# A change to a kernel

A Trainium2 kernel in raw Bass. Each change is traced through the code before it is run; then its result is given, and at the end why.

## The inputs

From the reference program:

~~~python
kernel_name = 'mk_gnn_resnorm_d4_gnn_r16_31a1ea'
~~~

The reference program's inputs, by name, type and shape:

~~~text
x: float32 [3125, 64]
src: int32 [103125]
dst: int32 [103125]
edge_attr_16: float32 [103125, 16]
edge_type_16: int32 [103125]
edge_type_4: int32 [103125]
edge_weight1: float32 [103125, 1]
L0_gnn_We: float32 [16, 64]
L0_gnn_be: float32 [64]
L0_gnn_W1: float32 [64, 64]
L0_gnn_b1: float32 [64]
L0_gnn_W2: float32 [64, 64]
L0_gnn_b2: float32 [64]
L1_gnn_We1: float32 [64, 128]
L1_gnn_as_e1: float32 [8, 16]
L1_gnn_ad_e1: float32 [8, 16]
L1_gnn_b_e1: float32 [128]
L1_gnn_bn1_g: float32 [128]
L1_gnn_bn1_b: float32 [128]
L1_gnn_We2: float32 [128, 256]
L1_gnn_as_e2: float32 [8, 32]
L1_gnn_ad_e2: float32 [8, 32]
L1_gnn_b_e2: float32 [32]
L1_gnn_Wd1: float32 [32, 128]
L1_gnn_as_d1: float32 [8, 16]
L1_gnn_ad_d1: float32 [8, 16]
L1_gnn_b_d1: float32 [128]
L1_gnn_bn2_g: float32 [128]
L1_gnn_bn2_b: float32 [128]
L1_gnn_Wd2: float32 [128, 512]
L1_gnn_as_d2: float32 [8, 64]
L1_gnn_ad_d2: float32 [8, 64]
L1_gnn_b_d2: float32 [64]
L2_gnn_W: float32 [4, 64, 64]
L2_gnn_b: float32 [4, 64]
L2_gnn_w_ih: float32 [192, 64]
L2_gnn_w_hh: float32 [192, 64]
L2_gnn_b_ih: float32 [192]
L2_gnn_b_hh: float32 [192]
L3_gnn_weight: float32 [16, 64, 64]
~~~

## The kernel

This version passes the check below. Parts that the changes do not touch are left out, as marked.

~~~python
from contextlib import ExitStack
import concourse.bass as bass
from concourse import mybir
ALU = mybir.AluOpType
ACT = mybir.ActivationFunctionType
AX = mybir.AxisListType.X
F32 = mybir.dt.float32
I32 = mybir.dt.int32
N, E, D = 3125, 103125, 64
NB = 25
NP = NB * 128
ACW = NP + 128
NT = 806
NTP = 812
SP, SL = 116, 896
K = 13
NG = NT // K
BIG = 1.0e30
CH = [(c, min(512, N - c)) for c in range(0, N, 512)]
CHP = [(c, min(512, NP - c)) for c in range(0, NP, 512)]
class Engine:
    def __init__(self, eng, sem):
        self.e, self.sem, self.n, self.seen = eng, sem, 0, {}
    def wait(self, *tokens):
        for t in tokens:
            if t is None:
                continue
            s, v = t
            if self.seen.get(s.name, 0) < v:
                self.seen[s.name] = v
                self.e.wait_ge(s, v)
    def did(self, ins):
        self.n += 1
        ins.then_inc(self.sem, 1)
        return (self.sem, self.n)
    @property
    def last(self):
        return (self.sem, self.n) if self.n else None
def build(nc, I, out):
    with ExitStack() as ctx:
        ctx.enter_context(nc.allow_non_contiguous_dma(reason="bias columns"))
        def sb(name, shape, dt=F32):
            return ctx.enter_context(nc.sbuf_tensor(name, shape, dt))
        def sem(name):
            return ctx.enter_context(nc.semaphore(name))
        V = Engine(nc.vector, sem("s_dve"))
        A = Engine(nc.scalar, sem("s_act"))
        T = Engine(nc.tensor, sem("s_pe"))
        G = Engine(nc.gpsimd, sem("s_pool"))
        S = Engine(nc.sync, sem("s_sync"))
        ps = [ctx.enter_context(nc.psum_tensor(f"ps{i}", [128, 512], F32)) for i in range(8)]
        bank = [None] * 8
        nsem = [0]
        class Dma:
            def __init__(self, name):
                nsem[0] += 1
                self.sem, self.n = sem(f"d_{name}"), 0
            def start(self, q, dst, src, after=()):
                q.wait(*after)
                q.e.dma_start(dst, src).then_inc(self.sem, 16)
                self.n += 16
                return self.all
            @property
            def all(self):
                return (self.sem, self.n)
        def dram(name, shape, dt=F32):
            return nc.dram_tensor(name, shape, dt).ap()
        ident = sb("ident", [128, 128])
        iota = sb("iota", [128, 128])
        ones = sb("ones", [1, 128])
        srcT = sb("srcT_s", [128, NT], I32)
        dstT = sb("dstT_s", [128, NT], I32)
        rel = sb("rel", [128, NT])
        ns = sb("ns", [SP, SL])
        ne = sb("ne", [SP, SL])
        first = sb("first", [SP, 1], I32)
        start = sb("start", [128, NB], I32)
        xn = sb("xn", [128, NB, D])
        pool = sb("pool", [128, NP + 1600 + 17200])
        xT = pool[:, 0:NP]
        wl = pool[:, NP:NP + 1600]
        arena = pool[:, NP + 1600:NP + 18800]
        ACC = sb("ACC", [128, 8 * SL + 8 * NTP])
        acc4 = ACC[:, 0:4 * ACW].rearrange("p (i n) -> p i n", i=4)
        acc = acc4[:, 0, :]
        accD = sb("accD", [8, ACW])
        wsT = sb("wsT", [128, NTP])
        sdn = sb("sdn", [128, NB, 8])
        idx4 = acc4[:, 1, 0:NT].bitcast(I32)
        idx16 = acc4[:, 1, NT:2 * NT].bitcast(I32)
        ew = acc4[:, 1, 2 * NT:3 * NT]
        R = 8 * K
        trow = sb("trow_s", [8, 3, NT])
        cst = sb("cst_s", [128, 1216])
        hmask, kmask = cst[0:R, 0:8], cst[0:R, 8:8 + K]
        hmT = cst[0:8, 32:32 + R]
        hx = {16: cst[0:8, 160:288], 32: cst[0:8, 288:544], 64: cst[0:8, 544:1056]}
        sel = {32: cst[:, 1056:1088], 64: cst[:, 1088:1152]}
        small = sb("small", [128, 256])
        dl = Dma("lists")
        for dst_, src_ in ((srcT, "srcT"), (dstT, "dstT"), (cst, "cst")):
            dl.start(S, dst_[:, :], I[src_][:, :])
        dstS = arena[0:SP, 0:SL + 2].bitcast(I32)
        dl.start(S, dstS, I["dstS"][:, :])
        dl.start(S, xn[:, :, :], I["x"].rearrange("(b p) f -> p b f", p=128))
        dl.start(S, xT[0:D, :], I["xT"][:, :])
        G.did(nc.gpsimd.memset(ident[:, :], 0.0))
        G.did(nc.gpsimd.iota(iota[:, :], [[1, 128]], base=0, channel_multiplier=0,
                             allow_small_or_imprecise_dtypes=True))
        G.wait(G.last)
        G.did(nc.gpsimd.affine_select(out=ident[:, :], in_=ident[:, :], compare_op=ALU.not_equal, fill=1.0,
                                      base=0, pattern=[[-1, 128]], channel_multiplier=1))
        t_const = G.last
        V.did(nc.vector.memset(ones[:, :], 1.0))
        V.did(nc.vector.memset(ACC[:, :], 0.0))
        t_ones = V.last
        V.wait(dl.all)
        V.did(nc.vector.tensor_copy(first[:, :], dstS[:, 1:2]))
        V.did(nc.vector.tensor_tensor(out=ns[:, :], in0=dstS[:, 1:SL + 1], in1=dstS[:, 0:SL], op=ALU.is_equal))
        V.did(nc.vector.tensor_tensor(out=ne[:, :], in0=dstS[:, 1:SL + 1], in1=dstS[:, 2:SL + 2], op=ALU.is_equal))
        V.did(nc.vector.tensor_scalar(dstT[:, :], dstT[:, :], 0.0, float(N), ALU.max, ALU.min))
        V.wait(V.last)
        brow = arena[0:1, 2000:2000 + NT]
        V.did(nc.vector.tensor_copy(brow, dstT[0:1, :]))
        t = V.last
        T.wait(t, t_ones)
        for i, (a, b) in enumerate(((0, 403), (403, NT))):
            T.did(nc.tensor.matmul(ps[i][:, 0:b - a], ones[0:1, 0:128], brow[:, a:b], start=True, stop=True))
        V.wait(T.last)
        for i, (a, b) in enumerate(((0, 403), (403, NT))):
            V.did(nc.vector.tensor_tensor(out=rel[:, a:b], in0=dstT[:, a:b], in1=ps[i][:, 0:b - a],
                                          op=ALU.subtract))
        V.wait(V.last)
        bank[0] = bank[1] = V.last
        edge_d = dram("edge_d", (SP * SL, 8))
        dz = Dma("zero")
        dz.start(S, edge_d.rearrange("(p j) h -> p (j h)", p=128), ACC[:, 8 * SL:8 * SL + NTP * 8],
                 after=(V.last,))
        cfl = sb("cfl", [SP, 2])
        V.did(nc.vector.tensor_reduce(out=cfl[:, 0:1], in_=ns[:, :], axis=AX, op=ALU.min))
        V.did(nc.vector.tensor_reduce(out=cfl[:, 1:2], in_=ne[:, :], axis=AX, op=ALU.min))
        frow = sb("frow", [8, 2, SP])
        cb = arena[0:SP, 3000:3016]
        V.wait(V.last)
        for k in range(2):
            V.did(nc.vector.tensor_copy(cb[:, 8 * k:8 * k + 8], cfl[:, k:k + 1].to_broadcast([SP, 8])))
        T.wait(V.last, t_const)
        for k in range(2):
            T.did(nc.tensor.transpose(ps[2][0:8, SP * k:SP * (k + 1)], cb[:, 8 * k:8 * k + 8], ident[0:SP, 0:SP]))
        V.wait(T.last)
        V.did(nc.vector.tensor_copy(frow[:, 0:2, :].rearrange("h a p -> h (a p)"), ps[2][0:8, 0:2 * SP]))
        bank[2] = V.last
        def windows(g):
            s0 = g * K // 4 * 4
            n = min(16, NT - s0)
            _, vals = nc.values_load_multi_w_load_instructions(
                dstT[0:1, s0:s0 + n], engines=[mybir.EngineType.DVE], min_val=0, max_val=N,
                skip_runtime_bounds_check_because="dstT is clamped to 0..N when it is loaded")
            return vals[g * K - s0:g * K - s0 + K]
        def rv(x):
            return x[:, ::-1]
        def scan(dst, src, back, init):
            V.wait(V.last)
            if back:
                V.did(nc.vector.tensor_tensor_scan(out=rv(dst), data0=rv(ne[:, :]), data1=rv(src), initial=init,
                                                   op0=ALU.mult, op1=ALU.add))
            else:
                V.did(nc.vector.tensor_tensor_scan(out=dst, data0=ns[:, :], data1=src, initial=init,
                                                   op0=ALU.mult, op1=ALU.add))
        def carry(ends, back):
            er, cr = small[0:1, 0:SP], small[0:1, SP:2 * SP]
            res, cmp_ = small[0:SP, 240:241], small[0:SP, 248:249]
            V.wait(V.last)
            V.did(nc.vector.tensor_copy(cmp_, ends))
            T.wait(V.last, bank[5], bank[6])
            T.did(nc.tensor.transpose(ps[5][0:1, 0:SP], cmp_, ident[0:SP, 0:SP]))
            V.wait(T.last)
            V.did(nc.vector.tensor_copy(er, ps[5][0:1, 0:SP]))
            V.did(nc.vector.memset(cr[:, SP - 1:SP] if back else cr[:, 0:1], 0.0))
            V.wait(V.last)
            if back:
                V.did(nc.vector.tensor_tensor_scan(out=rv(cr[:, 0:SP - 1]), data0=rv(frow[0:1, 1, 1:SP]),
                                                   data1=rv(er[:, 1:SP]), initial=0.0, op0=ALU.mult, op1=ALU.add))
            else:
                V.did(nc.vector.tensor_tensor_scan(out=cr[:, 1:SP], data0=frow[0:1, 0, 0:SP - 1],
                                                   data1=er[:, 0:SP - 1], initial=0.0, op0=ALU.mult, op1=ALU.add))
# ... lines 187 to 192 left out
        def reduce_back(src, a, b):
            scan(a, src, False, 0.0)
            scan(a, src, False, carry(a[:, SL - 1:SL], False))
            V.wait(V.last)
            V.did(nc.vector.tensor_tensor(out=b, in0=a, in1=ne[:, :], op=ALU.mult))
            V.wait(V.last)
            V.did(nc.vector.tensor_tensor(out=a, in0=a, in1=b, op=ALU.subtract))
            scan(b, a, True, 0.0)
            scan(b, a, True, carry(b[:, 0:1], True))
        ws = arena[0:SP, 8000:8000 + SL]
        srcS = arena[0:SP, 4000:4000 + SL].bitcast(I32)
        dsf = Dma("srcS")
        dsf.start(S, srcS, I["srcS"][:, :])
        sf, sa_, sb_ = (arena[0:SP, 5000 + SL * j:5000 + SL * (j + 1)]
                        for j in range(3))
        V.wait(dsf.all, V.last)
        V.did(nc.vector.tensor_tensor(out=sf, in0=srcS, in1=dstS[:, 1:SL + 1], op=ALU.is_equal))
        V.wait(V.last)
# ... lines 211 to 216 left out
        V.did(nc.vector.tensor_tensor(out=ws, in0=sb_, in1=sf, op=ALU.mult))
# ... lines 218 to 220 left out
        for c0, m in ((0, 4), (4, 3)):
# ... lines 222 to 228 left out
            bank[k] = V.last
        drow = Dma("trow")
        ti = trow[:, :, :].bitcast(I32)
        drow.start(S, ti.rearrange("h a t -> h (a t)"), I["trow"].rearrange("a t -> (a t)").partition_broadcast(8))
        cont, whole = trow[:, 0, :], trow[:, 1, :]
        V.wait(drow.all)
        V.did(nc.vector.tensor_tensor(out=whole, in0=ti[:, 0, :], in1=ti[:, 1, :], op=ALU.is_equal))
        V.wait(V.last)
        V.did(nc.vector.tensor_tensor(out=cont, in0=ti[:, 0, :], in1=ti[:, 2, :], op=ALU.is_equal))
# ... lines 238 to 240 left out
        def to_T(dst):
            for b0 in range(0, NB, 4):
                nb = min(4, NB - b0)
                k = (b0 // 4) % 4
                T.wait(V.last, t_const, bank[k])
                for b in range(b0, b0 + nb):
                    T.did(nc.tensor.transpose(ps[k][0:D, 128 * (b - b0):128 * (b - b0) + 128], xn[:, b, :],
                                              ident[:, :]))
                V.wait(T.last, bank[k])
                V.did(nc.vector.tensor_copy(dst[0:D, 128 * b0:128 * (b0 + nb)], ps[k][0:D, 0:128 * nb]))
                bank[k] = V.last
        def layernorm():
            sq = arena[:, 0:NB * D].rearrange("p (b f) -> p b f", f=D)
            mu, var, rs = small[:, 0:NB], small[:, 32:32 + NB], small[:, 64:64 + NB]
            def br(a):
                return a.unsqueeze(2).to_broadcast([128, NB, D])
            V.wait(V.last)
            V.did(nc.vector.tensor_reduce(out=mu, in_=xn[:, :, :], axis=AX, op=ALU.add))
# ... lines 259 to 274 left out
        def add_transposed(src):
            for b0 in range(0, NB, 8):
                nb = min(8, NB - b0)
                k = (b0 // 8) % 4
                T.wait(V.last, t_const, bank[k])
                for b in range(b0, b0 + nb):
                    T.did(nc.tensor.transpose(ps[k][:, D * (b - b0):D * (b - b0) + D], src[0:D, 128 * b:128 * b + 128],
                                              ident[0:D, 0:D]))
                V.wait(T.last)
                V.did(nc.vector.tensor_tensor(out=xn[:, b0:b0 + nb, :], in0=xn[:, b0:b0 + nb, :],
                                              in1=ps[k][:, 0:D * nb].rearrange("p (b f) -> p b f", f=D), op=ALU.add))
                bank[k] = V.last
        def gather_pass(name, table, idx, F, ready, message=None, FA=64, edge=None, pre=None):
            sg = [sem(f"g{j}_{name}") for j in range(2)]
            need = 2 * K * F + 2 * K * 128
            gb = [arena[:, j * K * F:(j + 1) * K * F].rearrange("p (k f) -> p k f", f=F) for j in range(2)]
            o0 = 2 * K * F
            oh = [arena[:, o0 + j * K * 128:o0 + (j + 1) * K * 128].rearrange("p (k f) -> p k f", f=128)
                  for j in range(2)]
            o1 = need
# ... lines 295 to 301 left out
            def adds(parts):
                regs = windows(parts[0][0] // K)
                for t0, m, k, done in parts:
                    V.wait(done)
                    for i in range(m):
                        r = regs[(t0 + i) % K]
                        a = acc[0:FA, bass.ds(r, 128)]
                        V.wait(V.last)
                        V.did(nc.vector.tensor_tensor(out=a, in0=a, in1=ps[k][0:FA, 128 * i:128 * i + 128],
                                                      op=ALU.add))
                    bank[k] = V.last
            parts = []
            for g in range(NG):
# ... lines 315 to 329 left out
                for c, (k0, m) in enumerate(chunks):
# ... lines 331 to 335 left out
                    for i in range(m):
                        T.did(nc.tensor.matmul(ps[bk][0:FA, 128 * i:128 * i + 128],
                                               msg[:, k0 + i, :], oh[b][:, k0 + i, :], start=True, stop=True))
                    parts.append((g * K + k0, m, bk, T.last))
                free_g[b] = free_o[b] = T.last
            adds(parts)
        def plain(g, b, gb, arrived, o1):
            return gb, arrived
        dw = Dma("w0")
        We, W1, W2 = wl[0:17, 0:64], wl[0:64, 64:128], wl[0:64, 128:192]
        b1, b2 = wl[0:64, 192:193], wl[0:1, 200:264]
# ... lines 347 to 351 left out
        dw.start(S, b2, I["L0_gnn_b2"].unsqueeze(0))
        V.wait(dl.all)
        V.did(nc.vector.tensor_copy(acc[0:D, 0:NP], xT[0:D, :]))
        ea_sem = [sem("ea0"), sem("ea1")]
        o_m = 2 * K * 64 + 2 * K * 128
        mb = [arena[:, o_m + j * K * 65:o_m + (j + 1) * K * 65].rearrange("p (k f) -> p k f", f=65) for j in range(2)]
        o_e = o_m + 2 * K * 65
        ea = [arena[0:17, o_e + j * K * 128:o_e + (j + 1) * K * 128] for j in range(2)]
        V.wait(V.last)
        for j in range(2):
            V.did(nc.vector.memset(mb[j][:, :, 64:65], 1.0))
        st = {"mm": [None, None], "ea": [None, None], "m": [None, None]}
        S.wait(V.last, dz.all)
        A.wait(V.last)
        def gine(g, b, gb, arrived, o1):
            S.wait(st["ea"][b])
            S.e.dma_start(ea[b], I["eaT"][:, g * K * 128:(g + 1) * K * 128]).then_inc(ea_sem[b], 16)
            T.wait((ea_sem[b], 16 * (g // 2 + 1)), dw.all, st["mm"][0])
            for k in range(K):
                T.did(nc.tensor.matmul(ps[6 + k // 8][:, 64 * (k % 8):64 * (k % 8) + 64],
                                       ea[b][:, 128 * k:128 * k + 128], We, start=True, stop=True))
            st["ea"][b] = T.last
            V.wait(T.last, arrived, st["m"][b])
            V.did(nc.vector.tensor_tensor(out=gb[:, 0:8, :], in0=gb[:, 0:8, :],
                                          in1=ps[6][:, :].rearrange("p (k f) -> p k f", f=64), op=ALU.add))
            V.did(nc.vector.tensor_tensor(out=gb[:, 8:K, :], in0=gb[:, 8:K, :],
                                          in1=ps[7][:, 0:64 * (K - 8)].rearrange("p (k f) -> p k f", f=64),
                                          op=ALU.add))
            st["mm"][0] = V.last
            A.wait(V.last)
            A.did(nc.scalar.activation(mb[b][:, :, 0:64], gb, ACT.Relu))
            st["m"][b] = A.last
            return mb[b], A.last
        gather_pass("l0", I["x"], srcT, 64, (V.last, dl.all), gine, FA=65)
        deg = acc[64:65, 0:NP]
        cum = xT[64:65, :]
        onz = arena[64:65, 0:NP]
        V.wait(V.last)
        V.did(nc.vector.memset(onz, 1.0))
        V.wait(V.last)
        V.did(nc.vector.tensor_tensor_scan(out=cum, data0=onz, data1=deg, initial=0.0, op0=ALU.mult, op1=ALU.add))
        V.wait(V.last)
        V.did(nc.vector.tensor_tensor(out=cum, in0=cum, in1=deg, op=ALU.subtract))
        T.wait(V.last, bank[7])
        for b in range(NB):
            T.did(nc.tensor.matmul(ps[7][:, b:b + 1], cum[:, 128 * b:128 * b + 128], onz[:, 0:1],
                                   start=True, stop=True))
        V.wait(T.last)
        V.did(nc.vector.tensor_copy(start[:, :], ps[7][:, 0:NB]))
        bank[7] = V.last
        for i, (c, w) in enumerate(CHP):
            k = i % 2
            T.wait(bank[k], V.last)
            T.did(nc.tensor.matmul(ps[k][0:D, 0:w], W1, acc[0:D, c:c + w], start=True, stop=True))
            A.wait(T.last)
            bank[k] = A.did(nc.scalar.activation(xT[0:D, c:c + w], ps[k][0:D, 0:w], ACT.Gelu, bias=b1))
        for b0 in range(0, NB, 8):
            nb = min(8, NB - b0)
            k = 2 + (b0 // 8) % 2
            T.wait(bank[k], A.last)
            for b in range(b0, b0 + nb):
                o = ps[k][:, D * (b - b0):D * (b - b0) + D]
                T.did(nc.tensor.matmul(o, xT[0:D, 128 * b:128 * b + 128], W2, start=True, stop=False))
                T.did(nc.tensor.matmul(o, ones[0:1, 0:128], b2, start=False, stop=True))
            V.wait(T.last)
            bank[k] = V.did(nc.vector.tensor_tensor(out=xn[:, b0:b0 + nb, :], in0=xn[:, b0:b0 + nb, :],
                                                    in1=ps[k][:, 0:D * nb].rearrange("p (b f) -> p b f", f=D),
                                                    op=ALU.add))
        layernorm()
        to_T(xT)
        def gat(name, kin, C, W_in, as_in, ad_in, dst):
            HC = 8 * C
            RW = HC + 8
            na = HC // 128
            w = wl[0:kin, 0:HC]
            av, dv = wl[:, 512:512 + HC], wl[:, 1024:1024 + HC]
            d = Dma(name + "_w")
            S.wait(T.last, A.last, V.last)
            d.start(S, w, W_in[:, :])
            d.start(S, av, as_in.rearrange("h c -> (h c)").partition_broadcast(128))
            d.start(S, dv, ad_in.rearrange("h c -> (h c)").partition_broadcast(128))
            ht = dram(name + "_h", (NP, RW))
            dtb = dram(name + "_d", (NP, 8))
            hb = [arena[:, j * RW:(j + 1) * RW] for j in range(4)]
            pr = arena[0:kin, 4 * RW:4 * RW + HC]
            wa = arena[0:kin, 4 * RW + HC:4 * RW + HC + 16]
            dt = [Dma(f"{name}_t{j}") for j in range(4)]
            wr = [None] * 4
            V.wait(d.all, V.last)
            A.wait(V.last)
            for k, vec in ((0, av), (1, dv)):
                V.wait(V.last)
                V.did(nc.vector.tensor_tensor(out=pr, in0=w, in1=vec[0:kin, :], op=ALU.mult))
                V.wait(V.last)
                V.did(nc.vector.tensor_reduce(out=wa[:, 8 * k:8 * k + 8], in_=pr.rearrange("p (h c) -> p h c", h=8),
                                              axis=AX, op=ALU.add))
            T.wait(V.last, A.last, d.all)
            for b in range(NB):
                j = b % 4
                xb = xT[0:kin, 128 * b:128 * b + 128]
                T.wait(bank[j], bank[4 + j % 2])
                T.did(nc.tensor.matmul(ps[j][:, 0:HC], xb, w, start=True, stop=True))
                T.did(nc.tensor.matmul(ps[4 + j % 2][:, 0:16], xb, wa, start=True, stop=True))
                A.wait(T.last, wr[j])
                ta = A.did(nc.scalar.activation(hb[j][:, 8:RW], ps[j][:, 0:HC], ACT.Copy))
                bank[j] = ta
                V.wait(T.last, wr[j])
                V.did(nc.vector.tensor_copy(hb[j][:, 0:8], ps[4 + j % 2][:, 0:8]))
                V.did(nc.vector.tensor_copy(sdn[:, b, :], ps[4 + j % 2][:, 8:16]))
                bank[4 + j % 2] = V.last
                wr[j] = dt[j].start(S, ht[128 * b:128 * b + 128, :], hb[j], after=(ta, V.last))
            dt[0].start(S, dtb.rearrange("(b p) h -> p b h", p=128), sdn[:, :, :])
            G.wait(*[x.all for x in dt], dz.all, V.last)
            sc = Dma(name + "_sc")
            for b in range(NB):
                rows = min(128, N - 128 * b)
                nc.gpsimd.indirect_dma_start(
                    out=edge_d, out_offset=bass.IndirectOffsetOnAxis(ap=start[0:rows, b:b + 1], axis=0),
                    in_=sdn[0:rows, b, :], in_offset=None).then_inc(sc.sem, 16)
                sc.n += 16
            ini = small[0:SP, 128:136]
            nc.gpsimd.indirect_dma_start(out=ini, out_offset=None, in_=dtb,
                                         in_offset=bass.IndirectOffsetOnAxis(ap=first[:, 0:1], axis=0)
                                         ).then_inc(sc.sem, 16)
            sc.n += 16
            Bf = ACC[0:SP, 0:8 * SL]
            ed = Bf.rearrange("p (j h) -> p j h", h=8)
            t_ed = Dma(name + "_ed")
            t_ed.start(S, Bf, edge_d.rearrange("(p j) h -> p (j h)", p=SP), after=(sc.all,))
            V.wait(t_ed.all, sc.all)
            for h in range(8):
                V.did(nc.vector.tensor_tensor_scan(out=ed[:, :, h], data0=ns[:, :], data1=ed[:, :, h],
                                                   initial=ini[:, h:h + 1], op0=ALU.mult, op1=ALU.add))
            UT = ACC[:, 8 * SL:8 * SL + 8 * NTP]
            stv = UT.rearrange("p (q c h) -> p c h q", c=7, h=8)
            sdt_d = dram(name + "_sdt", (128, 8 * NTP))
            n = 0
            for h in range(8):
                for c0, m in ((0, 4), (4, 3)):
                    k = n % 4
                    T.wait(bank[k], V.last)
                    for c in range(c0, c0 + m):
                        T.did(nc.tensor.transpose(ps[k][:, SP * (c - c0):SP * (c - c0) + SP],
                                                  ed[:, 128 * c:128 * c + 128, h], ident[0:SP, 0:SP]))
                    o, i = stv[:, c0:c0 + m, h, :], ps[k][:, 0:SP * m].rearrange("p (c q) -> p c q", q=SP)
                    if n % 2:
                        A.wait(T.last, t_ed.all)
                        bank[k] = A.did(nc.scalar.activation(o, i, ACT.Copy))
                    else:
                        V.wait(T.last)
                        bank[k] = V.did(nc.vector.tensor_copy(o, i))
                    n += 1
            t_sd = Dma(name + "_sdw")
            t_sd.start(S, sdt_d, UT, after=(A.last, V.last))
            V.wait(t_sd.all, T.last)
            V.did(nc.vector.memset(ACC[:, 0:na * ACW], 0.0))
            V.did(nc.vector.memset(accD[:, :], 0.0))
            V.did(nc.vector.memset(cf[:, :, :], -BIG))
            V.did(nc.vector.memset(nsx[:, :, 128:129], 0.0))
            sg = [sem(f"g{j}_{name}") for j in range(3)]
            sl_ = [sem(f"l{j}_{name}") for j in range(2)]
            gb = [pool[:, j * K * RW:(j + 1) * K * RW].rearrange("p (k f) -> p k f", f=RW) for j in range(3)]
            o0 = 3 * K * RW
            oh = pool[:, o0:o0 + K * 128].rearrange("p (k f) -> p k f", f=128)
            t_oh = [None] * K
            free_g = [None] * 3
            free_l = [None, None]
            last_add = [V.last]
            rdy = {}
            S.wait(t_sd.all)
            A.wait(V.last)
            def onehot(g, k, used):
                A.wait(used)
                A.did(nc.scalar.activation(oh[:, k, :], iota[:, :], ACT.Abs, scale=-1.0,
                                           bias=rel[:, g * K + k:g * K + k + 1]))
                A.wait(A.last)
                t_oh[k] = A.did(nc.scalar.activation(oh[:, k, :], oh[:, k, :], ACT.Relu, scale=-1.0,
                                                     bias=onec[:, 0:1]))
            def issue(g):
                b, b3 = g % 2, g % 3
                G.wait(free_g[b3])
                for k in range(K):
                    t = g * K + k
                    nc.gpsimd.indirect_dma_start(
                        out=gb[b3][:, k, :], out_offset=None, in_=ht,
                        in_offset=bass.IndirectOffsetOnAxis(ap=srcT[:, t:t + 1], axis=0)).then_inc(sg[b3], 16)
                S.wait(free_l[b])
                S.e.dma_start(dr[:, b, :], I["dstR"][g, :, :]).then_inc(sl_[b], 16)
                S.e.dma_start(sdl[:, b, :], sdt_d[:, R * g:R * g + R]).then_inc(sl_[b], 16)
            def chain(g):
                b, b3 = g % 2, g % 3
                arrived = (sg[b3], 16 * K * (g // 3 + 1))
                loaded = (sl_[b], 32 * (g // 2 + 1))
                V.wait(loaded)
                V.did(nc.vector.tensor_tensor(out=nsx[:, b, 0:128], in0=dr[:, b, 1:129], in1=dr[:, b, 0:128],
                                              op=ALU.is_equal))
                V.did(nc.vector.tensor_tensor(out=eqf[:, b, :], in0=dr[:, b, 1:129],
                                              in1=dr[:, b, 0:1].to_broadcast([R, 128]), op=ALU.is_equal))
                V.wait(V.last)
                V.did(nc.vector.tensor_scalar(pnx[:, b, :], nsx[:, b, 0:128], -1.0, BIG, ALU.add, ALU.mult))
                V.did(nc.vector.tensor_scalar(eqf[:, b, :], eqf[:, b, :], -1.0, BIG, ALU.add, ALU.mult))
                yield
                sv = gb[b3][:, :, 0:8]
                e2 = et[:, b, :]
                e3 = e2.rearrange("p (k h) -> p k h", h=8)
                V.wait(arrived)
                V.did(nc.vector.tensor_tensor(out=e3, in0=sv, in1=sdl[:, b, :].rearrange("p (k h) -> p k h", h=8),
                                              op=ALU.add))
                free_l[b] = V.last
                V.wait(V.last)
                V.did(nc.vector.scalar_tensor_tensor(out=e2, in0=e2, scalar=0.2, in1=e2, op0=ALU.mult, op1=ALU.max))
                T.wait(V.last, bank[6])
                tk = T.did(nc.tensor.transpose(ps[6][0:R, 0:128], e2, ident[:, :]))
                yield
                fw, t1, ml = fwx[:, 0, :], fwx[:, 1, :], fwx[:, 2, :]
                nef = nsx[:, b, 1:129]
                V.wait(tk)
                tv = V.did(nc.vector.tensor_tensor_scan(out=fw, data0=pnx[:, b, :], data1=ps[6][0:R, 0:128], initial=-BIG,
                                                   op0=ALU.add, op1=ALU.max))
                bank[6] = tv
# ... lines 572 to 585 left out
                for j in range(2):
                    tk = T.did(nc.tensor.matmul(ps[7][0:8, 16 * j:16 * j + K], lm[:, 8 * j:8 * j + 8], kmask,
                                           start=True, stop=True))
                yield
                c0, c1 = cf[:, b, :], cf[:, 1 - b, :]
# ... lines 591 to 600 left out
                T.wait(tv)
                tk = T.did(nc.tensor.matmul(ps[7][0:R, 64:64 + K], hmT, c0[:, 0:K], start=True, stop=True))
                yield
                V.wait(tv)
# ... lines 605 to 608 left out
                A.wait(V.last)
                ta = A.did(nc.scalar.activation(gxb, r0, ACT.Exp))
                yield
                T.wait(ta)
                for i in range(na):
                    tk = T.did(nc.tensor.matmul(ps[7][:, 128 + 16 * i:128 + 16 * i + K], hx[C][:, 128 * i:128 * i + 128],
                                           gxb, start=True, stop=True))
                yield
                V.wait(tk)
# ... lines 618 to 632 left out
                A.wait(V.last)
                ta = A.did(nc.scalar.activation(e2, e2, ACT.Exp))
                yield
                V.wait(ta)
                tv = V.did(nc.vector.tensor_tensor(out=sv, in0=e3, in1=wsT[:, g * K:g * K + K].unsqueeze(2)
                                              .to_broadcast([128, K, 8]), op=ALU.mult))
                yield
                V.wait(tv)
                gv = gb[b3][:, :, 8:RW].rearrange("p k (h c) -> p k h c", h=8)
                V.did(nc.vector.tensor_tensor(out=gv, in0=gv, in1=sv.unsqueeze(3).to_broadcast([128, K, 8, C]),
                                              op=ALU.mult))
# ... lines 644 to 659 left out
            def products(g):
# ... lines 661 to 664 left out
                for k in range(K):
                    t = g * K + k
                    if na < 4:
                        fb = db = t % 6
                        do = 128 * na
                    else:
                        fb, db, do = t % 4, 4 + t % 2, 0
                    T.wait(bank[fb], bank[db], t_oh[k])
                    for i in range(na):
                        T.did(nc.tensor.matmul(ps[fb][:, 128 * i:128 * i + 128],
                                               gb[b3][:, k, 8 + 128 * i:136 + 128 * i], oh[:, k, :],
                                               start=True, stop=True))
                    T.did(nc.tensor.matmul(ps[db][0:8, do:do + 128], gb[b3][:, k, 0:8], oh[:, k, :],
                                           start=True, stop=True))
                    late.append((t, b, k, fb, db, do, T.last))
                    if g + 1 < NG:
                        onehot(g + 1, k, T.last)
                    if k == K - 1:
                        free_g[b3] = T.last
                    if len(late) > (1 if na == 4 else 2):
                        add(regs, *late.pop(0))
                    yield
# ... lines 687 to 692 left out
            for g in range(NG + 1):
                if g + 1 < NG:
                    issue(g + 1)
                live = ([chain(g)] if g < NG else []) + ([products(g - 1)] if g else [])
                while live:
                    for x in list(live):
                        if next(x, 0) == 0:
                            live.remove(x)
            V.wait(V.last)
            V.did(nc.vector.tensor_scalar(accD[:, 0:NP], accD[:, 0:NP], 1e-16, None, ALU.add))
            V.wait(V.last)
            V.did(nc.vector.reciprocal(accD[:, 0:NP], accD[:, 0:NP]))
            T.wait(V.last)
            n = 0
            for c, w_ in CHP:
                for i in range(na):
# ... lines 709 to 711 left out
                    T.did(nc.tensor.matmul(ps[k][:, 0:w_], hx[C][:, 128 * i:128 * i + 128], accD[:, c:c + w_],
                                           start=True, stop=True))
                    V.wait(T.last)
                    a = acc4[:, i, c:c + w_]
                    bank[k] = V.did(nc.vector.tensor_tensor(out=a, in0=a, in1=ps[k][:, 0:w_], op=ALU.mult))
            if dst is None:
                return
            d = Dma(name + "_b")
            S.wait(V.last)
            d.start(S, small[0:C, 0:1], dst[1].unsqueeze(1))
            T.wait(V.last)
            V.wait(d.all)
            for j, (c, w_) in enumerate(CHP):
                k = 4 + j % 2
# ... lines 726 to 748 left out
        def batchnorm(b_in, g_in, bb_in, name):
            d = Dma(name)
            p = small[:, 0:8]
            part = small[:, 16:41]
            S.wait(V.last)
            for j, x in enumerate((b_in, g_in, bb_in)):
                d.start(S, p[:, j:j + 1], x.unsqueeze(1))
            V.wait(d.all, V.last)
            v = acc[:, 0:N]
            o = xT[:, 0:N]
            V.did(nc.vector.tensor_scalar(v, v, p[:, 0:1], None, ALU.add))
            V.wait(V.last)
# ... lines 761 to 780 left out
            V.did(nc.vector.tensor_tensor(out=p[:, 5:6], in0=p[:, 5:6], in1=p[:, 1:2], op=ALU.mult))
            V.did(nc.vector.memset(xT[:, N:NP], 0.0))
            V.wait(V.last)
            A.wait(V.last)
            A.did(nc.scalar.activation(o, v, ACT.Relu, bias=p[:, 2:3], scale=p[:, 5:6]))
            V.wait(A.last)
        L = "L1_gnn_"
        gat("a", 64, 16, I[L + "We1"], I[L + "as_e1"], I[L + "ad_e1"], None)
        batchnorm(I[L + "b_e1"], I[L + "bn1_g"], I[L + "bn1_b"], "bn1")
        gat("b", 128, 32, I[L + "We2"], I[L + "as_e2"], I[L + "ad_e2"], (xT, I[L + "b_e2"]))
        gat("c", 32, 16, I[L + "Wd1"], I[L + "as_d1"], I[L + "ad_d1"], None)
        batchnorm(I[L + "b_d1"], I[L + "bn2_g"], I[L + "bn2_b"], "bn2")
        gat("d", 128, 64, I[L + "Wd2"], I[L + "as_d2"], I[L + "ad_d2"], (xT, I[L + "b_d2"]))
        add_transposed(xT)
        layernorm()
        to_T(xT)
        dl2 = Dma("lists2")
        for dst_, src_ in ((ew.bitcast(F32), "ewT"), (idx4, "et4T"), (idx16, "et16T")):
            dl2.start(S, dst_, I[src_][:, :], after=(V.last, T.last))
        V.wait(dl2.all)
        V.did(nc.vector.scalar_tensor_tensor(out=idx4, in0=srcT[:, :], scalar=4.0, in1=idx4,
                                             op0=ALU.mult, op1=ALU.add))
        V.did(nc.vector.scalar_tensor_tensor(out=idx16, in0=srcT[:, :], scalar=16.0, in1=idx16,
                                             op0=ALU.mult, op1=ALU.add))
        dg = Dma("w2")
        wc = wl[0:D + 1, 0:256]
        wih, whh = wl[0:D, 256:448], wl[0:D, 448:640]
# ... lines 808 to 814 left out
        dg.start(S, bhh, I["L2_bhh"][:, :])
        V.wait(dg.all)
        V.did(nc.vector.memset(xT[D:D + 1, :], 1.0))
        V.did(nc.vector.tensor_tensor(out=brz, in0=bih[:, 0:2], in1=bhh[:, 0:2], op=ALU.add))
        def tables(name, wts, kin, width, per):
            tb = dram(name, (NP, width))
            dt = [Dma(f"{name}_{j}") for j in range(4)]
            wr = [None] * 4
            hb = [arena[:, j * width:(j + 1) * width] for j in range(4)]
            def block(b):
                j = b % 4
                for i, c in enumerate(range(0, width, 512)):
                    w = min(512, width - c)
                    k = 4 + (per * b + i) % 4
                    T.wait(bank[k])
                    tk = T.did(nc.tensor.matmul(ps[k][:, 0:w], xT[0:kin, 128 * b:128 * b + 128], wts[:, c:c + w],
                                                start=True, stop=True))
                    if (b + i) % 2:
                        V.wait(tk, wr[j])
                        bank[k] = V.did(nc.vector.tensor_copy(hb[j][:, c:c + w], ps[k][:, 0:w]))
                    else:
                        A.wait(tk, wr[j])
                        bank[k] = A.did(nc.scalar.activation(hb[j][:, c:c + w], ps[k][:, 0:w], ACT.Copy))
                    S.wait(bank[k])
                wr[j] = dt[j].start(S, tb[128 * b:128 * b + 128, :], hb[j])
            return tb, block, dt
        def barrier():
            for e in (T, A, V, S):
                e.wait(T.last, A.last, V.last)
        r_, z_, n_ = (arena[0:D, 4200 + 512 * j:4200 + 512 * (j + 1)].rearrange("p (a c) -> p a c", a=2)
                      for j in range(3))
        def gates(i, busy):
            j = i % 2
            c = 256 * i
            w = min(256, NP - c)
            h = xT[0:D, c:c + w]
            a = acc[0:D, c:c + w]
            prz, pih = ps[2 * j], ps[2 * j + 1]
            pr, pz, pi, ph = prz[0:D, 0:w], prz[0:D, 256:256 + w], pih[0:D, 0:w], pih[0:D, 256:256 + w]
            T.wait(bank[2 * j], bank[2 * j + 1])
            for q, o in ((0, pr), (1, pz)):
                T.did(nc.tensor.matmul(o, wih[:, 64 * q:64 * q + 64], a, start=True, stop=False))
                tk = T.did(nc.tensor.matmul(o, whh[:, 64 * q:64 * q + 64], h, start=False, stop=True))
            T.did(nc.tensor.matmul(pi, wih[:, 128:192], a, start=True, stop=True))
            tk2 = T.did(nc.tensor.matmul(ph, whh[:, 128:192], h, start=True, stop=True))
            yield
            r, z, n = r_[:, j, 0:w], z_[:, j, 0:w], n_[:, j, 0:w]
            A.wait(tk, busy[j])
            A.did(nc.scalar.activation(r, pr, ACT.Sigmoid, bias=brz[:, 0:1]))
            ta = A.did(nc.scalar.activation(z, pz, ACT.Sigmoid, bias=brz[:, 1:2]))
            bank[2 * j] = ta
            V.wait(ta, tk2)
            V.did(nc.vector.scalar_tensor_tensor(out=r, in0=ph, scalar=bhh[:, 2:3], in1=r, op0=ALU.add, op1=ALU.mult))
            V.wait(V.last)
            bank[2 * j + 1] = V.did(nc.vector.tensor_tensor(out=r, in0=r, in1=pi, op=ALU.add))
            A.wait(V.last)
            ta = A.did(nc.scalar.activation(n, r, ACT.Tanh, bias=bih[:, 2:3]))
            V.wait(ta)
            V.did(nc.vector.tensor_tensor(out=h, in0=h, in1=n, op=ALU.subtract))
            V.wait(V.last)
# ... lines 875 to 878 left out
        barrier()
        tb, block, dt = tables("t2_0", wc, D + 1, 256, 1)
        for b in range(NB):
            block(b)
        NC = (NB + 1) // 2
        for stp in range(5):
            rd = tuple(x.all for x in dt)
            V.wait(V.last)
            V.did(nc.vector.memset(acc[0:D, :], 0.0))
# ... lines 888 to 890 left out
            if stp < 4:
                tb, block, dt = tables(f"t2_{stp + 1}", wc, D + 1, 256, 1)
            cur = gates(0, busy)
            next(cur)
            for i in range(NC):
# ... lines 896 to 900 left out
                if stp < 4:
                    T.wait(busy[i % 2])
                    for b in range(2 * i, min(2 * i + 2, NB)):
                        block(b)
                cur = nxt
        barrier()
        add_transposed(xT)
        layernorm()
        to_T(xT)
        w3 = wl[0:D, 0:1024]
        d3 = Dma("w3")
        S.wait(V.last, T.last, A.last)
        d3.start(S, w3, I["L3_W"][:, :])
        T.wait(d3.all)
        barrier()
        tb, block, dt = tables("t3", w3, D, 1024, 2)
        for b in range(NB):
            block(b)
        rd = tuple(x.all for x in dt)
        V.wait(V.last)
        V.did(nc.vector.memset(acc[0:D, :], 0.0))
        def normed(g, b, gb, arrived, o1):
            V.wait(arrived)
            V.did(nc.vector.tensor_tensor(out=gb, in0=gb, in1=ew[:, g * K:(g + 1) * K].unsqueeze(2)
                                          .to_broadcast([128, K, D]), op=ALU.mult))
            return gb, V.last
        gather_pass("l3", tb.rearrange("n (t e) -> (n t) e", e=D), idx16, D, (*rd, A.last), normed)
        V.wait(V.last)
        V.did(nc.vector.tensor_scalar(acc[0:D, 0:NP], acc[0:D, 0:NP], 0.0, None, ALU.max))
        add_transposed(acc)
        layernorm()
        do = Dma("out")
        S.wait(V.last)
        do.start(S, out[0:24 * 128, :].rearrange("(b p) f -> p b f", p=128), xn[:, 0:24, :])
        do.start(S, out[24 * 128:N, :], xn[0:N - 24 * 128, 24, :])
        S.wait(do.all)
def kernel(**inputs):
    import numpy as np
# ... lines 939 to 943 left out
    def pad(v, n, fill=0):
        return np.concatenate([v, np.full((n - v.shape[0],) + v.shape[1:], fill, v.dtype)])
    def lay_t(v, fill=0):
        return pad(v, NT * 128, fill).reshape(NT, 128).T
# ... lines 948 to 970 left out
    arr["srcS"] = pad(a["src"], SP * SL).reshape(SP, SL)
    arr["x"] = pad(a["x"], NP)
    arr["xT"] = arr["x"].T
    ea = pad(a["edge_attr_16"], NT * 128).T
    arr["eaT"] = np.concatenate([ea, np.ones((1, NT * 128), ea.dtype)])
# ... lines 976 to 985 left out
    aps = {k[2:]: nc.dram_tensor(k, v.shape, mybir.dt.from_np(v.dtype), kind="ExternalInput").ap()
           for k, v in arr.items()}
    out = nc.dram_tensor("o", (N, D), F32, kind="ExternalOutput").ap()
# ... lines 989 to 992 left out
~~~

## The check

Each version is built for the chip and then run in the instruction-level simulator with its race detector on. The run must end, and the outputs must be finite and agree with the reference within bounds. A version can fail by a data race, a semaphore race, a deadlock, NaN or inf, wrong values, a read of memory that it has not written, or a refusal by the build. The simulator fills memory that was never written with NaN and refuses most reads of bytes that still belong to an earlier tile.

## Change 1, to the kernel above

~~~diff
--- before.py
+++ after.py
@@ -76,16 +76,17 @@
         first = sb("first", [SP, 1], I32)
         start = sb("start", [128, NB], I32)
         xn = sb("xn", [128, NB, D])
-        pool = sb("pool", [128, NP + 1600 + 17200])
+        pool = sb("pool", [128, NP + 1600 + 17150])
         xT = pool[:, 0:NP]
         wl = pool[:, NP:NP + 1600]
-        arena = pool[:, NP + 1600:NP + 18800]
+        arena = pool[:, NP + 1600:NP + 18750]
         ACC = sb("ACC", [128, 8 * SL + 8 * NTP])
         acc4 = ACC[:, 0:4 * ACW].rearrange("p (i n) -> p i n", i=4)
         acc = acc4[:, 0, :]
         accD = sb("accD", [8, ACW])
         wsT = sb("wsT", [128, NTP])
         sdn = sb("sdn", [128, NB, 8])
+        ssn = sb("ssn", [128, NB, 8])
         idx4 = acc4[:, 1, 0:NT].bitcast(I32)
         idx16 = acc4[:, 1, NT:2 * NT].bitcast(I32)
         ew = acc4[:, 1, 2 * NT:3 * NT]
@@ -445,23 +446,17 @@
                 V.wait(V.last)
                 V.did(nc.vector.tensor_reduce(out=wa[:, 8 * k:8 * k + 8], in_=pr.rearrange("p (h c) -> p h c", h=8),
                                               axis=AX, op=ALU.add))
-            T.wait(V.last, A.last, d.all)
+            T.wait(V.last, A.last, d.all, bank[4])
             for b in range(NB):
-                j = b % 4
-                xb = xT[0:kin, 128 * b:128 * b + 128]
-                T.wait(bank[j], bank[4 + j % 2])
-                T.did(nc.tensor.matmul(ps[j][:, 0:HC], xb, w, start=True, stop=True))
-                T.did(nc.tensor.matmul(ps[4 + j % 2][:, 0:16], xb, wa, start=True, stop=True))
-                A.wait(T.last, wr[j])
-                ta = A.did(nc.scalar.activation(hb[j][:, 8:RW], ps[j][:, 0:HC], ACT.Copy))
-                bank[j] = ta
-                V.wait(T.last, wr[j])
-                V.did(nc.vector.tensor_copy(hb[j][:, 0:8], ps[4 + j % 2][:, 0:8]))
-                V.did(nc.vector.tensor_copy(sdn[:, b, :], ps[4 + j % 2][:, 8:16]))
-                bank[4 + j % 2] = V.last
-                wr[j] = dt[j].start(S, ht[128 * b:128 * b + 128, :], hb[j], after=(ta, V.last))
-            dt[0].start(S, dtb.rearrange("(b p) h -> p b h", p=128), sdn[:, :, :])
-            G.wait(*[x.all for x in dt], dz.all, V.last)
+                T.did(nc.tensor.matmul(ps[4][:, 16 * b:16 * b + 16], xT[0:kin, 128 * b:128 * b + 128], wa,
+                                       start=True, stop=True))
+            sco = ps[4][:, 0:16 * NB].rearrange("p (b k) -> p b k", k=16)
+            V.wait(T.last)
+            V.did(nc.vector.tensor_copy(ssn[:, :, :], sco[:, :, 0:8]))
+            t_sc = bank[4] = V.did(nc.vector.tensor_copy(sdn[:, :, :], sco[:, :, 8:16]))
+            d_d = Dma(name + "_dd")
+            d_d.start(S, dtb.rearrange("(b p) h -> p b h", p=128), sdn[:, :, :], after=(t_sc,))
+            G.wait(d_d.all, dz.all, t_sc, T.last, A.last)
             sc = Dma(name + "_sc")
             for b in range(NB):
                 rows = min(128, N - 128 * b)
@@ -477,8 +472,23 @@
             Bf = ACC[0:SP, 0:8 * SL]
             ed = Bf.rearrange("p (j h) -> p j h", h=8)
             t_ed = Dma(name + "_ed")
-            t_ed.start(S, Bf, edge_d.rearrange("(p j) h -> p (j h)", p=SP), after=(sc.all,))
-            V.wait(t_ed.all, sc.all)
+            for b in range(NB):
+                j = b % 4
+                T.wait(bank[j])
+                T.did(nc.tensor.matmul(ps[j][:, 0:HC], xT[0:kin, 128 * b:128 * b + 128], w, start=True, stop=True))
+                V.wait(wr[j], t_sc)
+                V.did(nc.vector.tensor_copy(hb[j][:, 0:8], ssn[:, b, :]))
+                if b % 2:
+                    V.wait(T.last)
+                    bank[j] = V.did(nc.vector.tensor_copy(hb[j][:, 8:RW], ps[j][:, 0:HC]))
+                else:
+                    A.wait(T.last, wr[j])
+                    bank[j] = A.did(nc.scalar.activation(hb[j][:, 8:RW], ps[j][:, 0:HC], ACT.Copy))
+                wr[j] = dt[j].start(S, ht[128 * b:128 * b + 128, :], hb[j], after=(bank[j], V.last))
+                if b == 15:
+                    t_ed.start(S, Bf, edge_d.rearrange("(p j) h -> p (j h)", p=SP), after=(sc.all,))
+            G.wait(*[x.all for x in dt])
+            V.wait(t_ed.all, sc.all, V.last)
             for h in range(8):
                 V.did(nc.vector.tensor_tensor_scan(out=ed[:, :, h], data0=ns[:, :], data1=ed[:, :, h],
                                                    initial=ini[:, h:h + 1], op0=ALU.mult, op1=ALU.add))
~~~

### Trace

1. The hunks in order.
 - Hunk 1: `pool` loses 50 columns (22000 to 21950), `arena` ends at `NP + 18750`, and a new tile `ssn` [128, 25, 8] F32 appears.
 - Hunk 2 (`gat`): all score matmuls go to `ps[4]`, 16 columns per block. `ssn` and `sdn` are filled by two copies. `dtb` gets its own semaphore `d_d`. `G.wait` no longer names `dt` but gains `T.last, A.last`.
 - Hunk 3 (`gat`): the feature matmuls move behind the scatter issue and fill `hb[j]` by ACT or DVE. `t_ed` starts at b == 15. `G.wait` on `dt` comes after the loop, and `V.wait` gains `V.last`.

2. Does the smaller pool still hold every view? For C=64, RW=520, so `gb` takes 3·13·520 = 20280 columns and `oh` takes 13·128 = 1664, ending at 21944 of 21950. The `gine` buffers end at 6682 + 3328 = 10010 of arena's 17150, `ws` ends at 8896, and `tables` needs 4·1024. All fit. SBUF changes by -200 + 800 = +600 bytes per partition. The printed tiles sum to about 201992 bytes of roughly 212992, and the allocations of `cf`, `nsx`, `dr` and others are left out, so the total cannot be formed. Nothing printed overflows.

3. Are the score matmuls legal in one bank? b=0 writes columns 0:16, b=12 writes 192:208, b=24 writes 384:400, within the 512 fp32 of a bank. Each has `start=True, stop=True`. The Trainium skill says `first_mm` clears written bits of the whole bank but not data, and no column here is accumulated twice. The values survive. `T.wait(V.last, A.last, d.all, bank[4])` precedes them and includes the last DVE reader of that bank.

4. Who writes `ssn` and `sdn` before they are read? `V.wait(T.last)` precedes `tensor_copy(ssn..., sco[:, :, 0:8])` and the `sdn` copy, whose token is `t_sc`. The view `sco` is [128, 25, 16], so the slices match [128, 25, 8]. Reads of `ssn` follow `V.wait(wr[j], t_sc)`, and `t_sc` counts past the `ssn` copy. An earlier `gat`'s scatter reads of `sdn` ended before `V.wait(t_ed.all, sc.all, V.last)`. Both tiles are sound.

5. Does the scatter start too early? `d_d.start(..., after=(t_sc,))` writes `dtb`; `G.wait(d_d.all, dz.all, t_sc, T.last, A.last)` covers `dtb`, the zeroing of `edge_d`, and `sdn`. The loop does not touch `small`, so this is ordered.

6. Can `t_ed` at b == 15 hit live ACC data? It waits `sc.all`, and those DMAs were issued after G waited T, A and V. The prior users of `acc` (batchnorm's `activation(o, v, ...)`, old matmuls and adds) precede these tokens. Loop iterations 16 to 24 touch `hb`, `xT`, `w`, `ssn` and `ps[0..3]`, not ACC. Could S stall forever on `sc.all`? G's scatter needs only tokens from before the loop, so no cycle forms.

7. The loop itself.
 - b=0: T waits `bank[0]`, DVE writes `hb[0][:, 0:8]`, ACT writes the rest, and the DMA waits both.
 - b=1: DVE writes both parts.
 - b=4: DVE and ACT wait `wr[0]` = 16 before refilling slot 0.
 - b=24: slot 0, its seventh DMA, value 112.
 - Slots 1 to 3 end at 96, with b = 21, 22, 23 as their last users.
 One DMA per semaphore is in flight at a time, so no count mixes. PSUM banks 0..3 are released by the engine that read them, and `bank[j]` is rewritten to it.

8. Which waits went with the old G line? Formerly G waited every `dt` before the scatter, so `sc.all` carried the completion of every `hb` read to `V.wait(t_ed.all, sc.all)` and, through `A.wait(V.last)`, to ACT. Now `sc.all` says nothing about `dt`, and the new `G.wait(*[x.all for x in dt])` informs only G. Who else overwrites the `hb` bytes later?

9. Gathers into `gb` start at pool column 0 and cover `xT`, `wl` and part of arena. They are issued by G after its `dt` wait; each `dt` DMA followed its matmul and copies, so these are closed.

10. `oh` is written by ACT, not G. For C=16 (`gat` a and c), RW = 136 and `o0` = 3·13·136 = 5304. Arena starts at pool column 3200 + 1600 = 4800. `hb[3]` is arena 408:544, that is pool 5208:5344. Thus `oh[:, 0, :]` (5304:5432) overlaps the last 40 columns of `hb[3]`. For C=32, `oh` starts at 10296 and `hb` ends at 5856; for C=64, it starts at 20280. Only a and c collide.

11. Does ACT learn that block 23's DMA (`dt[3]` reaching 96) has finished reading? After it, ACT waits block 24's `T.last` and `wr[0]`, T's transposes, `t_ed.all` (issued at b == 15, before block 23), then `A.wait(V.last)`. DVE waited `wr[0]`, `t_ed.all`, `sc.all`, `t_sd.all` and T. T waited banks and DVE. `t_sd` waits `A.last, V.last` only. None names `dt[3]`'s 96.

12. Can the shared SP queue supply the order? The Trainium skill says completion is not FIFO per issuing engine, though a later descriptor's completion on one queue of one SDMA engine implies earlier ones have finished reading. `t_sd` follows block 23 on SP with 128 rows, so on hardware the read is plausibly over. That is an inference from descriptors, not a semaphore order; a detector working from waits would see none. Step 8's lost chain therefore matters.

13. When does ACT first write `oh`? `onehot` does `A.wait(used)` and writes `oh[:, k, :]`. `products(0)` waits `t_oh[k]`, so group 0's one-hots must be issued earlier, likely in the omitted lines before the main loop; part of `products` and `chain` is also omitted. The printed `onehot` holds no `dt` wait.

14. Weighing: shapes, values, banks and deadlock come out clean. The unclosed place is the ACT write of `oh[:, 0, 0:40]` against block 23's DMA read of `hb[3]` in `gat` a, repeated in c, because G's wait on `dt` moved behind the scatter. The forecast is a data race, with doubt about queue order in the detector and about the omitted lines.

Verdict before the run: it fails with a data race (chance of passing: 36 in 100).

### Result

The version passed the check.

## Why change 1 passed

A near version failed with a data race:

~~~text
RaceCondition: Single-core race (core 0)
READ(ssn) without proper synchronization with prior op WRITE(ssn) which is DVE instruction #1065, but this READ is only synchronized with DVE instructions through #1064.
Prior Instruction I-12311 : DVE TensorCopy wait:S[s_pe]>=1759 out=[dt.float32@ssn_set:[[200, 128], [1, 200]]] in=[dt.float32@ps4_set:[[512, 128], [16, 25], [1, 8]]]  update:S[s_dve]++1
Current Instruction I-12399 : DVE TensorCopy out=[dt.float32@pool_set+4800:[[21950, 128], [1, 8]]] in=[dt.float32@ssn_set:[[200, 128], [1, 8]]]  update:S[s_dve]++1
~~~

From that version to this one:

~~~diff
--- before.py
+++ after.py
@@ -477,5 +477,5 @@
                 T.wait(bank[j])
                 T.did(nc.tensor.matmul(ps[j][:, 0:HC], xT[0:kin, 128 * b:128 * b + 128], w, start=True, stop=True))
-                V.wait(wr[j])
+                V.wait(wr[j], t_sc)
                 V.did(nc.vector.tensor_copy(hb[j][:, 0:8], ssn[:, b, :]))
                 if b % 2:
~~~

The place most easily broken is the first read of the new tile `ssn`. `tensor_copy(ssn[:, :, :], sco[:, :, 0:8])` writes it on DVE, and `tensor_copy(hb[j][:, 0:8], ssn[:, b, :])` reads it on DVE.

The rule is that program order on DVE does not make a read after a write safe. The Trainium skill says that the DRAIN is no fence for data, and the message enforces the same.

The line that keeps it right is `V.wait(wr[j], t_sc)`. `t_sc` is the token of the `sdn` copy that follows the `ssn` copy, so it covers both.

The near version had only `V.wait(wr[j])`. `wr` starts as `[None] * 4`, so nothing is waited for at b = 0. Its message names the pair: write I-12311 (DVE #1065, from `ps4`) and read I-12399 (synchronized only through #1064). The read's output, `pool_set+4800`, is column NP + 1600, where `hb[0]` starts, which fits block 0.

The other exposed pair is `hb[3]`, read by block 23's DMA, against ACT's later write of `oh`. The printed lines order it through `t_sd`, issued later on the same queue: `V.wait(t_sd.all, T.last)`, then `A.wait(V.last)`. That this chain is what the checker credited is likely; no message shows it.

On a chip. No chip run of this version is shown, and a pass in the simulator leaves that open.

The trace in hindsight. Step 12 went wrong. It stated that a later completion on one queue of one SDMA engine implies that earlier descriptors have finished reading. It then set this aside with "a detector working from waits would see none", an assumption about the checker that was never tested.

The hazard is ACT overwriting bytes that a DMA reads, so finished reading is enough. Block 23's copy and `t_sd` are both issued on SP and both span 128 partitions, so by the Trainium skill's rule for k each uses all 16 engines. The wait on `t_sd.all` therefore covers block 23's read, and `A.wait(V.last)` passes that to ACT.

Step 11 looked only for a wait naming `dt[3]`'s 96, and step 14 ranked the overlap as a race on that basis. The overlap itself, pool 5304:5344, is counted correctly.

Step 4 closed the real hazard of the near version with the right line. The second fault that the trace suspected did not appear in the passing run.

To carry over. When a change stages values in a new tile between two DVE copies, look for a semaphore wait that covers the writer. When it drops a wait on a DMA that only reads, check whether a later DMA on the same queue and the same engines, whose completion is waited for, already covers that read.
